# Rescheduling the Pool engine's embedding gathers and quarter stores among the per-tile diagonal and fold work

A Trainium2 kernel in raw Bass, reviewed for correctness before it was run.

## The reference

~~~python
import numpy as np
import jax
import jax.numpy as jnp
def _softmax(x, axis=-1):
    return jax.nn.softmax(x, axis=axis)
def _gelu(x):
    return jax.nn.gelu(x, approximate=True)
def _silu(x):
    return jax.nn.silu(x)
def _sigmoid(x):
    return jax.nn.sigmoid(x)
def _layernorm(x, axis=-1, eps=1e-05):
    m = jnp.mean(x, axis=axis, keepdims=True)
    v = jnp.var(x, axis=axis, keepdims=True)
    return (x - m) / jnp.sqrt(v + eps)
def _scatter_add(tgt, idx, src, axis=0):
    return tgt.at[idx].add(src)
def _segment_sum(src, seg, n):
    return jax.ops.segment_sum(src, seg, n)
kernel_name = 'mk_dlrm_tower_d1_rec_r8_05922e'
def setup_inputs(seed: int=0):
    np.random.seed(seed)
    _w = jnp.asarray
    def _rec_inputs():
        import jax
        import jax.numpy as jnp
        _tk = jax.random.key(seed)
        dense_ctx = jax.random.normal(jax.random.fold_in(_tk, 190), (512, 16), jnp.float32)
        ids = jnp.stack([jax.random.randint(jax.random.fold_in(_tk, 200 + f), (512,), 0, v, jnp.int32) for f, v in enumerate([125000, 125000, 125000, 12500, 12500, 12500, 125000, 12500, 125000, 12500, 1250, 12500, 125000, 1000, 12500, 125000, 12500, 125000, 125000, 125000, 125000, 125000, 125000, 125000, 1250, 1000, 1250, 1000, 1000, 12500, 12500, 1000, 1000, 1000, 1250, 1000, 1000, 1000, 12500])], axis=1)
        tbl_0 = 0.05 * jax.random.normal(jax.random.fold_in(_tk, 500 + 0), (125000, 16), jnp.float32)
        tbl_1 = 0.05 * jax.random.normal(jax.random.fold_in(_tk, 500 + 1), (125000, 16), jnp.float32)
        tbl_2 = 0.05 * jax.random.normal(jax.random.fold_in(_tk, 500 + 2), (125000, 16), jnp.float32)
        tbl_3 = 0.05 * jax.random.normal(jax.random.fold_in(_tk, 500 + 3), (12500, 16), jnp.float32)
        tbl_4 = 0.05 * jax.random.normal(jax.random.fold_in(_tk, 500 + 4), (12500, 16), jnp.float32)
        tbl_5 = 0.05 * jax.random.normal(jax.random.fold_in(_tk, 500 + 5), (12500, 16), jnp.float32)
        tbl_6 = 0.05 * jax.random.normal(jax.random.fold_in(_tk, 500 + 6), (125000, 16), jnp.float32)
        tbl_7 = 0.05 * jax.random.normal(jax.random.fold_in(_tk, 500 + 7), (12500, 16), jnp.float32)
        tbl_8 = 0.05 * jax.random.normal(jax.random.fold_in(_tk, 500 + 8), (125000, 16), jnp.float32)
        tbl_9 = 0.05 * jax.random.normal(jax.random.fold_in(_tk, 500 + 9), (12500, 16), jnp.float32)
        tbl_10 = 0.05 * jax.random.normal(jax.random.fold_in(_tk, 500 + 10), (1250, 16), jnp.float32)
        tbl_11 = 0.05 * jax.random.normal(jax.random.fold_in(_tk, 500 + 11), (12500, 16), jnp.float32)
        tbl_12 = 0.05 * jax.random.normal(jax.random.fold_in(_tk, 500 + 12), (125000, 16), jnp.float32)
        tbl_13 = 0.05 * jax.random.normal(jax.random.fold_in(_tk, 500 + 13), (1000, 16), jnp.float32)
        tbl_14 = 0.05 * jax.random.normal(jax.random.fold_in(_tk, 500 + 14), (12500, 16), jnp.float32)
        tbl_15 = 0.05 * jax.random.normal(jax.random.fold_in(_tk, 500 + 15), (125000, 16), jnp.float32)
        tbl_16 = 0.05 * jax.random.normal(jax.random.fold_in(_tk, 500 + 16), (12500, 16), jnp.float32)
        tbl_17 = 0.05 * jax.random.normal(jax.random.fold_in(_tk, 500 + 17), (125000, 16), jnp.float32)
        tbl_18 = 0.05 * jax.random.normal(jax.random.fold_in(_tk, 500 + 18), (125000, 16), jnp.float32)
        tbl_19 = 0.05 * jax.random.normal(jax.random.fold_in(_tk, 500 + 19), (125000, 16), jnp.float32)
        tbl_20 = 0.05 * jax.random.normal(jax.random.fold_in(_tk, 500 + 20), (125000, 16), jnp.float32)
        tbl_21 = 0.05 * jax.random.normal(jax.random.fold_in(_tk, 500 + 21), (125000, 16), jnp.float32)
        tbl_22 = 0.05 * jax.random.normal(jax.random.fold_in(_tk, 500 + 22), (125000, 16), jnp.float32)
        tbl_23 = 0.05 * jax.random.normal(jax.random.fold_in(_tk, 500 + 23), (125000, 16), jnp.float32)
        tbl_24 = 0.05 * jax.random.normal(jax.random.fold_in(_tk, 500 + 24), (1250, 16), jnp.float32)
        tbl_25 = 0.05 * jax.random.normal(jax.random.fold_in(_tk, 500 + 25), (1000, 16), jnp.float32)
        tbl_26 = 0.05 * jax.random.normal(jax.random.fold_in(_tk, 500 + 26), (1250, 16), jnp.float32)
        tbl_27 = 0.05 * jax.random.normal(jax.random.fold_in(_tk, 500 + 27), (1000, 16), jnp.float32)
        tbl_28 = 0.05 * jax.random.normal(jax.random.fold_in(_tk, 500 + 28), (1000, 16), jnp.float32)
        tbl_29 = 0.05 * jax.random.normal(jax.random.fold_in(_tk, 500 + 29), (12500, 16), jnp.float32)
        tbl_30 = 0.05 * jax.random.normal(jax.random.fold_in(_tk, 500 + 30), (12500, 16), jnp.float32)
        tbl_31 = 0.05 * jax.random.normal(jax.random.fold_in(_tk, 500 + 31), (1000, 16), jnp.float32)
        tbl_32 = 0.05 * jax.random.normal(jax.random.fold_in(_tk, 500 + 32), (1000, 16), jnp.float32)
        tbl_33 = 0.05 * jax.random.normal(jax.random.fold_in(_tk, 500 + 33), (1000, 16), jnp.float32)
        tbl_34 = 0.05 * jax.random.normal(jax.random.fold_in(_tk, 500 + 34), (1250, 16), jnp.float32)
        tbl_35 = 0.05 * jax.random.normal(jax.random.fold_in(_tk, 500 + 35), (1000, 16), jnp.float32)
        tbl_36 = 0.05 * jax.random.normal(jax.random.fold_in(_tk, 500 + 36), (1000, 16), jnp.float32)
        tbl_37 = 0.05 * jax.random.normal(jax.random.fold_in(_tk, 500 + 37), (1000, 16), jnp.float32)
        tbl_38 = 0.05 * jax.random.normal(jax.random.fold_in(_tk, 500 + 38), (12500, 16), jnp.float32)
        _rk = jax.random.fold_in(_tk, 7)
        W_top1 = 0.05 * jax.random.normal(jax.random.fold_in(_tk, 801), (400, 512), jnp.float32)
        W_top2 = 0.0441942 * jax.random.normal(jax.random.fold_in(_tk, 802), (512, 256), jnp.float32)
        W_top3 = 0.0625 * jax.random.normal(jax.random.fold_in(_tk, 803), (256, 1), jnp.float32)
        b_top1 = jnp.zeros((512,), jnp.float32)
        b_top2 = jnp.zeros((256,), jnp.float32)
        return (dense_ctx, ids, tbl_0, tbl_1, tbl_2, tbl_3, tbl_4, tbl_5, tbl_6, tbl_7, tbl_8, tbl_9, tbl_10, tbl_11, tbl_12, tbl_13, tbl_14, tbl_15, tbl_16, tbl_17, tbl_18, tbl_19, tbl_20, tbl_21, tbl_22, tbl_23, tbl_24, tbl_25, tbl_26, tbl_27, tbl_28, tbl_29, tbl_30, tbl_31, tbl_32, tbl_33, tbl_34, tbl_35, tbl_36, tbl_37, tbl_38, W_top1, b_top1, W_top2, b_top2, W_top3)
    dense_ctx, ids, tbl_0, tbl_1, tbl_2, tbl_3, tbl_4, tbl_5, tbl_6, tbl_7, tbl_8, tbl_9, tbl_10, tbl_11, tbl_12, tbl_13, tbl_14, tbl_15, tbl_16, tbl_17, tbl_18, tbl_19, tbl_20, tbl_21, tbl_22, tbl_23, tbl_24, tbl_25, tbl_26, tbl_27, tbl_28, tbl_29, tbl_30, tbl_31, tbl_32, tbl_33, tbl_34, tbl_35, tbl_36, tbl_37, tbl_38, W_top1, b_top1, W_top2, b_top2, W_top3 = _rec_inputs()
    def _L0_rec_setup():
        import jax, jax.numpy as jnp
        import numpy as np
        B, F0, D = (512, 39, 16)
        CIN = [128, 128, 128]
        def _cin_layer(X0, Xi, W, b):
            H = W.shape[0]
            F0_, Fi = (X0.shape[1], Xi.shape[1])
            Wr = W.reshape(H, F0_, Fi)
            return jnp.einsum('hjk,bjd,bkd->bhd', Wr, X0, Xi) + b[None, :, None]
        key = jax.random.key(seed)
        ks = jax.random.split(key, 4)
        x = jax.random.normal(ks[0], (B, F0, D), dtype=jnp.float32)
        fields = [F0] + CIN
        inp = {'embedded_features': x}
        for i in range(len(CIN)):
            cin = F0 * fields[i]
            cout = fields[i + 1]
            kw = jax.random.fold_in(ks[1], i)
            inp[f'W{i}'] = jax.random.normal(kw, (cout, cin), dtype=jnp.float32) / np.sqrt(cin)
            inp[f'b{i}'] = jnp.zeros((cout,), dtype=jnp.float32)
        return inp
    _L0_rec_all = _L0_rec_setup()
    _L0_rec_in = {k: v for k, v in _L0_rec_all.items() if k in ('W0', 'b0', 'W1', 'b1', 'W2', 'b2')}
    del _L0_rec_all
    return {'dense_ctx': dense_ctx, 'ids': ids, 'tbl_0': tbl_0, 'tbl_1': tbl_1, 'tbl_2': tbl_2, 'tbl_3': tbl_3, 'tbl_4': tbl_4, 'tbl_5': tbl_5, 'tbl_6': tbl_6, 'tbl_7': tbl_7, 'tbl_8': tbl_8, 'tbl_9': tbl_9, 'tbl_10': tbl_10, 'tbl_11': tbl_11, 'tbl_12': tbl_12, 'tbl_13': tbl_13, 'tbl_14': tbl_14, 'tbl_15': tbl_15, 'tbl_16': tbl_16, 'tbl_17': tbl_17, 'tbl_18': tbl_18, 'tbl_19': tbl_19, 'tbl_20': tbl_20, 'tbl_21': tbl_21, 'tbl_22': tbl_22, 'tbl_23': tbl_23, 'tbl_24': tbl_24, 'tbl_25': tbl_25, 'tbl_26': tbl_26, 'tbl_27': tbl_27, 'tbl_28': tbl_28, 'tbl_29': tbl_29, 'tbl_30': tbl_30, 'tbl_31': tbl_31, 'tbl_32': tbl_32, 'tbl_33': tbl_33, 'tbl_34': tbl_34, 'tbl_35': tbl_35, 'tbl_36': tbl_36, 'tbl_37': tbl_37, 'tbl_38': tbl_38, 'W_top1': W_top1, 'b_top1': b_top1, 'W_top2': W_top2, 'b_top2': b_top2, 'W_top3': W_top3, 'L0_rec_W0': _L0_rec_in['W0'], 'L0_rec_b0': _L0_rec_in['b0'], 'L0_rec_W1': _L0_rec_in['W1'], 'L0_rec_b1': _L0_rec_in['b1'], 'L0_rec_W2': _L0_rec_in['W2'], 'L0_rec_b2': _L0_rec_in['b2']}
def reference(dense_ctx, ids, tbl_0, tbl_1, tbl_2, tbl_3, tbl_4, tbl_5, tbl_6, tbl_7, tbl_8, tbl_9, tbl_10, tbl_11, tbl_12, tbl_13, tbl_14, tbl_15, tbl_16, tbl_17, tbl_18, tbl_19, tbl_20, tbl_21, tbl_22, tbl_23, tbl_24, tbl_25, tbl_26, tbl_27, tbl_28, tbl_29, tbl_30, tbl_31, tbl_32, tbl_33, tbl_34, tbl_35, tbl_36, tbl_37, tbl_38, W_top1, b_top1, W_top2, b_top2, W_top3, L0_rec_W0, L0_rec_b0, L0_rec_W1, L0_rec_b1, L0_rec_W2, L0_rec_b2):
    import jax
    import jax.numpy as jnp
    def _L0_rec_ref(embedded_features, W0, b0, W1, b1, W2, b2):
        import jax, jax.numpy as jnp
        import numpy as np
        B, F0, D = (512, 39, 16)
        CIN = [128, 128, 128]
        def _cin_layer(X0, Xi, W, b):
            H = W.shape[0]
            F0_, Fi = (X0.shape[1], Xi.shape[1])
            Wr = W.reshape(H, F0_, Fi)
            return jnp.einsum('hjk,bjd,bkd->bhd', Wr, X0, Xi) + b[None, :, None]
        X0 = embedded_features
        Ws = [(W0, b0), (W1, b1), (W2, b2)]
        Xi = X0
        res = []
        for W, b in Ws:
            Xi = _cin_layer(X0, Xi, W, b)
            res.append(Xi.sum(axis=2))
        return jnp.concatenate(res, axis=1)
    e = jnp.stack([tbl_0[ids[:, 0]], tbl_1[ids[:, 1]], tbl_2[ids[:, 2]], tbl_3[ids[:, 3]], tbl_4[ids[:, 4]], tbl_5[ids[:, 5]], tbl_6[ids[:, 6]], tbl_7[ids[:, 7]], tbl_8[ids[:, 8]], tbl_9[ids[:, 9]], tbl_10[ids[:, 10]], tbl_11[ids[:, 11]], tbl_12[ids[:, 12]], tbl_13[ids[:, 13]], tbl_14[ids[:, 14]], tbl_15[ids[:, 15]], tbl_16[ids[:, 16]], tbl_17[ids[:, 17]], tbl_18[ids[:, 18]], tbl_19[ids[:, 19]], tbl_20[ids[:, 20]], tbl_21[ids[:, 21]], tbl_22[ids[:, 22]], tbl_23[ids[:, 23]], tbl_24[ids[:, 24]], tbl_25[ids[:, 25]], tbl_26[ids[:, 26]], tbl_27[ids[:, 27]], tbl_28[ids[:, 28]], tbl_29[ids[:, 29]], tbl_30[ids[:, 30]], tbl_31[ids[:, 31]], tbl_32[ids[:, 32]], tbl_33[ids[:, 33]], tbl_34[ids[:, 34]], tbl_35[ids[:, 35]], tbl_36[ids[:, 36]], tbl_37[ids[:, 37]], tbl_38[ids[:, 38]]], axis=1)
    z = _L0_rec_ref(e, L0_rec_W0, L0_rec_b0, L0_rec_W1, L0_rec_b1, L0_rec_W2, L0_rec_b2)
    z = z.reshape(z.shape[0], -1)
    h = jnp.concatenate([z, dense_ctx], axis=1)
    h = jnp.maximum(h @ W_top1 + b_top1, 0.0)
    h = jnp.maximum(h @ W_top2 + b_top2, 0.0)
    y = h @ W_top3
    return y
_drawn_inputs = setup_inputs
def setup_inputs(seed=0):
    import zlib
    import numpy as np
    out = dict(_drawn_inputs(seed))
    spreads = {'b_top1': (0.0, 0.1),
     'b_top2': (0.0, 0.1),
     'L0_rec_b0': (0.0, 0.1),
     'L0_rec_b1': (0.0, 0.1),
     'L0_rec_b2': (0.0, 0.1)}
    factors = {'tbl_0': 8.0,
     'tbl_1': 6.311,
     'tbl_2': 5.347,
     'tbl_3': 7.092,
     'tbl_4': 8.0,
     'tbl_5': 8.0,
     'tbl_6': 8.0,
     'tbl_7': 6.921,
     'tbl_8': 8.0,
     'tbl_9': 8.0,
     'tbl_10': 8.0,
     'tbl_11': 6.361,
     'tbl_12': 8.0,
     'tbl_13': 8.0,
     'tbl_14': 4.308,
     'tbl_15': 5.997,
     'tbl_16': 8.0,
     'tbl_17': 8.0,
     'tbl_18': 8.0,
     'tbl_19': 6.028,
     'tbl_20': 7.17,
     'tbl_21': 8.0,
     'tbl_22': 8.0,
     'tbl_23': 8.0,
     'tbl_24': 8.0,
     'tbl_25': 7.184,
     'tbl_26': 5.78,
     'tbl_27': 8.0,
     'tbl_28': 8.0,
     'tbl_29': 8.0,
     'tbl_30': 6.985,
     'tbl_31': 6.124,
     'tbl_32': 8.0,
     'tbl_33': 6.159,
     'tbl_34': 8.0,
     'tbl_35': 7.858,
     'tbl_36': 8.0,
     'tbl_37': 6.918,
     'tbl_38': 8.0,
     'L0_rec_W0': 3.079}
    for name, (base, spread) in spreads.items():
        noise = np.random.default_rng([zlib.crc32(name.encode()), seed]).standard_normal(out[name].shape)
        drawn = base * np.exp(spread * noise) if base else spread * noise
        out[name] = jnp.asarray(drawn.astype(out[name].dtype))
    for name, factor in factors.items():
        out[name] = (out[name] * factor).astype(out[name].dtype)
    return out
~~~

## The kernel before

This version deadlocked:

~~~text
DeadlockException: Deadlock detected!
simulate(): machine quiescent with 6 timeline(s) still parked — deadlock:
  core 0 I-100: parked on SemWait { wait: SyncWait { sync_type: semaphore, id: 111, ant_name: Some("emb_stored1"), wait_mode: sem_ge_imm, wait_value: Some(16), wait_reg: None }, receive_overhead_ns: 0 }
  core 0 I-2187: parked on SemWait { wait: SyncWait { sync_type: semaphore, id: 118, ant_name: Some("x0_loaded"), wait_mode: sem_ge_reg, wait_value: None, wait_reg: Some("Activation_tmp_2183") }, receive_overhead_ns: 4 }
  core 0 I-2802: parked on SemWait { wait: SyncWait { sync_type: semaphore, id: 119, ant_name: Some("stack_hi"), wait_mode: sem_ge_reg, wait_value: None, wait_reg: Some("DVE_tmp_2799") }, receive_overhead_ns: 7 }
  core 0 I-3093: parked on SemWait { wait: SyncWait { sync_type: semaphore, id: 120, ant_name: Some("stack_lo"), wait_mode: sem_ge_reg, wait_value: None, wait_reg: Some("PE_tmp_1348") }, receive_overhead_ns: 12 }
  core 0 I-3118: parked on DeviceAcquire { device: Engine { engine: DVE, component: WAIT_STAGE }, role: OTHER, parts: DeviceParts { mask: 65535, mode: 0 } }
  core 0 I-502: parked on SemWait { wait: SyncWait { sync_type: semaphore, id: 131, ant_name: Some("act_scaled"), wait_mode: sem_ge_imm, wait_value: Some(87), wait_reg: None }, receive_overhead_ns: 8 }
  Core 0: SP waits for PL, PL waits for ACT, ACT waits for SP.
  The program has branches, so an instruction said to be still to come may never run.
[cut]
~~~

~~~python
from contextlib import ExitStack
import concourse.bass as bass
from concourse import mybir
B, F, D, H = 512, 39, 16, 128
P = 128
COLS = 512
TILES_PER_GROUP = COLS // P
GROUPS = B * D // COLS
TILES = GROUPS * TILES_PER_GROUP
GB = COLS // D
TB = P // D
QUARTERS = B // P
FD = F * D
J1 = F + 1
SHIFTS = F // 2 + 1
PER_BLOCK = P // F
BLOCKS = -(-SHIFTS // PER_BLOCK)
ROWS = [F * min(PER_BLOCK, SHIFTS - PER_BLOCK * b) for b in range(BLOCKS)]
PAIRS = PER_BLOCK * F
LO = 64
STACK = LO + F
UNITS = COLS // H
CHUNKS = -(-F // UNITS)
WIDTH = [min(UNITS, F - UNITS * c) for c in range(CHUNKS)]
T_BANKS = 5
ACT_CHUNKS = [0, 1, 3, 4, 6, 7, 9]
DVE_CHUNKS = [c for c in range(CHUNKS) if c not in ACT_CHUNKS]
NA, ND = len(ACT_CHUNKS), len(DVE_CHUNKS)
RED = 4
HR = H // RED
X0_COPIES = 5
W2_SLOT = 5
W2_LOADS = -(-F // W2_SLOT)
W2_SLOTS = 3
PIECES = [(0, 3), (3, 4)]
FOLD = 8
TOP1, TOP2 = 512, 256
M1, M2 = TOP1 // P, TOP2 // P
SEL_AT = [6 + 4 * b for b in range(BLOCKS)]
PAIR_AT = [9 + 4 * b for b in range(BLOCKS)]
SUM_AT = (3, 4, 6, 7)
def tower_program(nc, ids, tables, dense_t, pair_a, pair_b, w1, w2, b0, b1, b2,
                  top1, top_b1, top2, top_b2, top3, select, consts, out):
    f32, f32r, i32 = mybir.dt.float32, mybir.dt.float32r, mybir.dt.int32
    ALU = mybir.AluOpType
    ACT = mybir.ActivationFunctionType
    AX = mybir.AxisListType
    ctx = ExitStack()
    with ctx:
        def sb(name, shape, dt=f32):
            return ctx.enter_context(nc.sbuf_tensor(name, shape, dt))
        def pb(name, shape):
            return ctx.enter_context(nc.psum_tensor(name, shape, f32))
        def sem(name):
            return ctx.enter_context(nc.semaphore(name))
        idx = sb("idx", [P, QUARTERS * F], i32)
        emb = sb("emb", [P, 2, FD])
        emb_dram = nc.dram_tensor("emb_scratch", (B, FD), f32, kind="Internal").ap()
        rep = sb("rep", [PAIRS, COLS])
        raw = sb("raw", [STACK, COLS])
        stack = sb("stack", [STACK, COLS], f32r)
        x0t = sb("x0t", [P, TILES_PER_GROUP, J1])
        diag = sb("diag", [P, 2, TB, J1])
        pairs = sb("pairs", [PAIRS, 2, COLS])
        x1 = sb("x1", [P, COLS])
        x1_hi = sb("x1_hi", [P, COLS], f32r)
        x1_lo = sb("x1_lo", [P, COLS], f32r)
        prod = sb("prod", [P, 2, J1, H])
        x2 = sb("x2", [P, 2, H])
        G = sb("G", [P, J1, B])
        w1_hi = sb("w1_hi", [P, F * H], f32r)
        w1_lo = sb("w1_lo", [P, F * H], f32r)
        w2_ring = sb("w2_ring", [P, W2_SLOTS, W2_SLOT * H])
        w_pair = sb("w_pair", [PAIRS, BLOCKS, H])
        sel = sb("sel", [STACK, BLOCKS * PAIRS + J1], f32r)
        mask = sb("mask", [P, TB])
        z0 = sb("z0", [P, B])
        z2 = sb("z2", [P, B])
        dense = sb("dense", [D, B])
        bias = sb("bias", [P, 2 + M1 + M2])
        bias16 = sb("bias16", [P, 1])
        w3 = sb("w3", [P, M2])
        y = sb("y", [1, B])
        flat_g = G[:, :, :].rearrange("p j b -> p (j b)")
        w1_raw = flat_g[:, 0:F * H]
        at = F * H
        pair_a_raw = flat_g[0:PAIRS, at:at + BLOCKS * H]
        at += BLOCKS * H
        pair_b_raw = flat_g[0:PAIRS, at:at + BLOCKS * H]
        at += BLOCKS * H
        sel_raw = flat_g[0:STACK, at:at + BLOCKS * PAIRS + J1]
        flat_p = prod[:, :, :, :].rearrange("p a j h -> p (a j h)")
        wt1 = flat_p[:, 0:4 * TOP1].rearrange("p (c n) -> p c n", c=4)
        wt2 = flat_p[:, 4 * TOP1:4 * TOP1 + M1 * TOP2].rearrange("p (c n) -> p c n", c=M1)
        at = 4 * TOP1 + M1 * TOP2
        h1 = flat_p[:, at:at + M1 * B].rearrange("p (c n) -> p c n", c=M1)
        at += M1 * B
        h2 = flat_p[:, at:at + M2 * B].rearrange("p (c n) -> p c n", c=M2)
        t_bank = [pb(f"t_bank{i}", [P, COLS]) for i in range(T_BANKS)]
        sel_bank = pb("sel_bank", [P, COLS])
        x1_bank = pb("x1_bank", [P, COLS])
        small_bank = pb("small_bank", [P, COLS])
        g_psum = small_bank[:, 0:TB * J1].rearrange("p (b j) -> p b j", b=TB)
        x0t_psum = t_bank[(CHUNKS - 1) % T_BANKS][:, WIDTH[-1] * H:WIDTH[-1] * H + J1]
        ids_loaded = sem("ids_loaded")
        w_loaded = sem("w_loaded")
        small_loaded = sem("small_loaded")
        raw_zeroed = sem("raw_zeroed")
        ones_set = sem("ones_set")
        bias16_ready = sem("bias16_ready")
        gathered = [sem(f"gathered{q}") for q in range(QUARTERS)]
        emb_stored = [sem(f"emb_stored{q}") for q in range(QUARTERS)]
        w_split_hi = sem("w_split_hi")
        w_split_lo = sem("w_split_lo")
        sel_ready = sem("sel_ready")
        wpair_ready = sem("wpair_ready")
        x0_loaded = sem("x0_loaded")
        stack_hi = sem("stack_hi")
        stack_lo = sem("stack_lo")
        x0t_mm = sem("x0t_mm")
        x0t_ready = sem("x0t_ready")
        sel_mm = sem("sel_mm")
        pair_ready = sem("pair_ready")
        pair_mm = sem("pair_mm")
        x1_ready = sem("x1_ready")
        x1_hi_ready = sem("x1_hi_ready")
        x1_lo_ready = sem("x1_lo_ready")
        z0_ready = sem("z0_ready")
        t_mm = sem("t_mm")
        act_scaled = sem("act_scaled")
        dve_scaled = sem("dve_scaled")
        summed = sem("summed")
        folded = sem("folded")
        diag_ready = sem("diag_ready")
        g_mm = sem("g_mm")
        g_copied = sem("g_copied")
        w2_loaded = [sem(f"w2_loaded{i}") for i in range(W2_SLOTS)]
        w2_used = sem("w2_used")
        z2_ready = sem("z2_ready")
        top_loaded = sem("top_loaded")
        top_mm = sem("top_mm")
        h_ready = sem("h_ready")
        y_ready = sem("y_ready")
        y_stored = sem("y_stored")
        block = ctx.enter_context(nc.Block())
        def scaled_before(t, c):
            tile, chunk = (t, c - T_BANKS) if c >= T_BANKS else (t - 1, c - T_BANKS + CHUNKS)
            if chunk in ACT_CHUNKS:
                return act_scaled, tile * NA + (ACT_CHUNKS.index(chunk) + 1)
            return dve_scaled, tile * ND + (DVE_CHUNKS.index(chunk) + 1)
        @block.sync
        def _(sp):
            sp.dma_start(idx[:, :].rearrange("p (q f) -> p q f", q=QUARTERS),
                         ids.rearrange("(q p) f -> p q f", p=P)).then_inc(ids_loaded, 16)
            sp.dma_start(sel_raw, select).then_inc(w_loaded, 16)
            sp.dma_start(pair_a_raw, pair_a).then_inc(w_loaded, 16)
            sp.dma_start(pair_b_raw, pair_b).then_inc(w_loaded, 16)
            sp.dma_start(w1_raw, w1).then_inc(w_loaded, 16)
            for slot in range(2):
                sp.dma_start(prod[:, slot, F, :], b1.to_broadcast([P, H])).then_inc(small_loaded, 16)
            sp.dma_start(mask[:, :], consts).then_inc(small_loaded, 16)
            sp.dma_start(bias[:, 0:1], b0).then_inc(small_loaded, 16)
            sp.dma_start(bias[:, 1:2], b2).then_inc(small_loaded, 16)
            sp.dma_start(bias[:, 2:2 + M1], top_b1).then_inc(small_loaded, 16)
            sp.dma_start(bias[:, 2 + M1:], top_b2).then_inc(small_loaded, 16)
            sp.dma_start(w3[:, :], top3).then_inc(small_loaded, 16)
            sp.dma_start(dense[:, :], dense_t).then_inc(small_loaded, 16)
            for i in range(W2_SLOTS):
                sp.dma_start(w2_ring[:, i, :], w2[:, i * W2_SLOT * H:(i + 1) * W2_SLOT * H]).then_inc(w2_loaded[i], 16)
            sp.wait_ge(raw_zeroed, 1)
            def load_x0(g):
                src = emb_dram[bass.ds(g * GB, GB), :].rearrange("b (f d) -> f b d", d=D)
                for dst, row in ((rep, 0), (rep, F), (rep, 2 * F), (raw, 0), (raw, LO)):
                    sp.dma_start(dst[row:row + F, :].rearrange("f (b d) -> f b d", d=D), src).then_inc(x0_loaded, 16)
            for q in range(QUARTERS):
                sp.wait_ge(emb_stored[q], 16)
                if q == 0:
                    load_x0(0)
                with sp.Fori(max(q * GROUPS // QUARTERS, 1), (q + 1) * GROUPS // QUARTERS) as g:
                    sp.wait_ge(pair_ready, g * BLOCKS)
                    sp.wait_ge(stack_lo, g)
                    load_x0(g)
            sp.wait_ge(summed, TILES * RED)
            for c in range(3):
                sp.dma_start(wt1[:, c, :], top1[c * P:(c + 1) * P, :]).then_inc(top_loaded, 16)
            sp.dma_start(wt1[0:D, 3, :], top1[3 * P:3 * P + D, :]).then_inc(top_loaded, 16)
            sp.dma_start(wt2, top2.rearrange("(c p) n -> p c n", p=P)).then_inc(top_loaded, 16)
            for i in range(W2_SLOTS, W2_LOADS):
                n = min(W2_SLOT, F - i * W2_SLOT)
                sp.wait_ge(w2_used, i - W2_SLOTS + 1)
                sp.dma_start(w2_ring[:, i % W2_SLOTS, 0:n * H],
                             w2[:, i * W2_SLOT * H:(i * W2_SLOT + n) * H]).then_inc(w2_loaded[i % W2_SLOTS], 16)
            sp.wait_ge(y_ready, 1)
            sp.dma_start(out.rearrange("b o -> o b"), y[:, :]).then_inc(y_stored, 16)
            sp.wait_ge(y_stored, 16)
        @block.gpsimd
        def _(pool):
            pool.memset(raw[:, :], 0.0).then_inc(raw_zeroed, 1)
            pool.memset(x0t[:, :, :], 1.0).then_inc(ones_set, 1)
            pool.wait_ge(ids_loaded, 16)
            def gather(q, f):
                if q >= 2 and f == 0:
                    pool.wait_ge(emb_stored[q - 2], 16)
                pool.indirect_dma_start(
                    out=emb[:, q % 2, f * D:(f + 1) * D], out_offset=None, in_=tables[f],
                    in_offset=bass.IndirectOffsetOnAxis(ap=idx[:, q * F + f:q * F + f + 1], axis=0),
                ).then_inc(gathered[q], 16)
            def store(q):
                pool.wait_ge(gathered[q], 16 * F)
                pool.dma_start(emb_dram[q * P:(q + 1) * P, :], emb[:, q % 2, :]).then_inc(emb_stored[q], 16)
            def diagonal(t, slot, first):
                pool.wait_ge(x0t_ready, t + 1)
                if not first:
                    pool.wait_ge(g_mm, t - 1)
                pool.tensor_tensor(
                    diag[:, slot % 2, :, :],
                    x0t[:, slot:slot + 1, :].to_broadcast([P, TB, J1]),
                    mask[:, :].unsqueeze(2).to_broadcast([P, TB, J1]), ALU.mult).then_inc(diag_ready, 1)
            def fold(t, slot):
                ends = 2 * FOLD // UNITS
                pool.wait_ge(act_scaled, t * NA + sum(c < ends for c in ACT_CHUNKS))
                pool.wait_ge(dve_scaled, t * ND + sum(c < ends for c in DVE_CHUNKS))
                pool.tensor_tensor(prod[:, slot % 2, FOLD:2 * FOLD, :], prod[:, slot % 2, FOLD:2 * FOLD, :],
                                   prod[:, slot % 2, 0:FOLD, :], ALU.add).then_inc(folded, 1)
            for f in range(F):
                gather(0, f)
            store(0)
            pool.wait_ge(small_loaded, 16 * 9)
            per_quarter = TILES // QUARTERS
            share = -(-F // (per_quarter - 1))
            for q in range(QUARTERS - 1):
                for i in range(per_quarter):
                    for f in range(i * share, min((i + 1) * share, F)):
                        gather(q + 1, f)
                    if i == per_quarter - 1:
                        store(q + 1)
                    t = q * per_quarter + i
                    diagonal(t, t % TILES_PER_GROUP, t < 2)
                    fold(t, t)
            with pool.Fori(GROUPS - GROUPS // QUARTERS, GROUPS) as g:
                for s in range(TILES_PER_GROUP):
                    diagonal(g * TILES_PER_GROUP + s, s, False)
                    fold(g * TILES_PER_GROUP + s, s)
        @block.tensor
        def _(pe):
            def select_pairs(g, b):
                if b == 0:
                    pe.wait_ge(stack_lo, g + 1)
                if not (b == 0 and isinstance(g, int) and g == 0):
                    pe.wait_ge(pair_ready, g * BLOCKS + b)
                pe.matmul(sel_bank[0:ROWS[b], :], sel[:, b * PAIRS:b * PAIRS + ROWS[b]], stack[:, :],
                          start=True, stop=True).then_inc(sel_mm, 1)
            def pair_product(g, b):
                pe.wait_ge(pair_ready, g * BLOCKS + (b + 1))
                if b == 0 and not (isinstance(g, int) and g == 0):
                    pe.wait_ge(x1_ready, g)
                pe.matmul(x1_bank[:, :], w_pair[0:ROWS[b], b, :], pairs[0:ROWS[b], b % 2, :],
                          start=b == 0, stop=b == BLOCKS - 1).then_inc(pair_mm, 1)
            def transpose_x0(s):
                pe.matmul(x0t_psum, stack[:, s * P:(s + 1) * P], sel[:, BLOCKS * PAIRS:],
                          start=True, stop=True).then_inc(x0t_mm, 1)
            def g_product(t, slot):
                pe.wait_ge(summed, (t + 1) * RED)
                pe.wait_ge(diag_ready, t + 1)
                if not (isinstance(t, int) and t == 0):
                    pe.wait_ge(g_copied, t)
                pe.matmul(small_bank[:, 0:TB * J1], x2[:, slot % 2, :],
                          diag[:, slot % 2, :, :].rearrange("p b j -> p (b j)"),
                          start=True, stop=True).then_inc(g_mm, 1)
            def t_chunk(t, s, c, first_tile, last):
                if not (first_tile and c < T_BANKS):
                    pe.wait_ge(*scaled_before(t, c))
                if c == CHUNKS - 1 - T_BANKS:
                    pe.wait_ge(x0t_ready, TILES if last else t + TILES_PER_GROUP)
                if c == CHUNKS - 1 and not last:
                    transpose_x0(s)
                cols = slice(c * COLS, c * COLS + WIDTH[c] * H)
                acc = t_bank[c % T_BANKS][:, 0:WIDTH[c] * H]
                hi, lo = x1_hi[:, s * P:(s + 1) * P], x1_lo[:, s * P:(s + 1) * P]
                pe.matmul(acc, hi, w1_hi[:, cols], start=True, stop=False)
                pe.matmul(acc, hi, w1_lo[:, cols], start=False, stop=False)
                pe.matmul(acc, lo, w1_hi[:, cols], start=False, stop=True).then_inc(t_mm, 1)
            def group(g, first=False, last=False):
                for s in range(TILES_PER_GROUP):
                    t = g * TILES_PER_GROUP + s
                    pe.wait_ge(x1_lo_ready, g * len(PIECES) + (1 if s < 3 else 2))
                    for c in range(CHUNKS):
                        p = s * CHUNKS + c
                        t_chunk(t, s, c, first and s == 0, last)
                        if c == 5 and not (first and s < 2):
                            g_product(t - 2, s)
                        if not last:
                            if p in SEL_AT:
                                select_pairs(g + 1, SEL_AT.index(p))
                            if p in PAIR_AT:
                                pair_product(g + 1, PAIR_AT.index(p))
            pe.wait_ge(sel_ready, 1)
            pe.wait_ge(wpair_ready, 1)
            for b in range(BLOCKS):
                select_pairs(0, b)
                if b < TILES_PER_GROUP:
                    if b > 0:
                        pe.wait_ge(x0t_ready, b)
                    transpose_x0(b)
                if b > 0:
                    pair_product(0, b - 1)
            pair_product(0, BLOCKS - 1)
            pe.wait_ge(w_split_lo, 1)
            group(0, first=True)
            with pe.Fori(1, GROUPS - 1) as g:
                group(g)
            group(GROUPS - 1, last=True)
            g_product(TILES - 2, 0)
            g_product(TILES - 1, 1)
            pe.wait_ge(g_copied, TILES)
            for j in range(F):
                i, k = j // W2_SLOT, j % W2_SLOT
                if k == 0:
                    pe.wait_ge(w2_loaded[i % W2_SLOTS], 16 * (i // W2_SLOTS + 1))
                mm = pe.matmul(t_bank[0][:, :], w2_ring[:, i % W2_SLOTS, k * H:(k + 1) * H], G[:, j, :],
                               start=j == 0, stop=j == F - 1)
                if k == W2_SLOT - 1 or j == F - 1:
                    mm.then_inc(w2_used, 1)
            pe.wait_ge(top_loaded, 16 * 5)
            pe.wait_ge(z0_ready, GROUPS)
            feats = [z0[:, :], G[:, F, :], dense[:, :], z2[:, :]]
            weights = [(0, P), (1, P), (3, D), (2, P)]
            for m in range(M1):
                for n in range(3):
                    w, k = weights[n]
                    pe.matmul(t_bank[1 + m][:, :], wt1[0:k, w, m * P:(m + 1) * P], feats[n],
                              start=n == 0, stop=False)
            pe.wait_ge(z2_ready, 1)
            for m in range(M1):
                pe.matmul(t_bank[1 + m][:, :], wt1[:, 2, m * P:(m + 1) * P], feats[3],
                          start=False, stop=True).then_inc(top_mm, 1)
            for m in range(M2):
                for c in range(M1):
                    pe.wait_ge(h_ready, c + 1)
                    mm = pe.matmul((sel_bank, x1_bank)[m][:, :], wt2[:, c, m * P:(m + 1) * P], h1[:, c, :],
                                   start=c == 0, stop=c == M1 - 1)
                mm.then_inc(top_mm, 1)
            for m in range(M2):
                pe.wait_ge(h_ready, M1 + m + 1)
                mm = pe.matmul(small_bank[0:1, :], w3[:, m:m + 1], h2[:, m, :], start=m == 0, stop=m == M2 - 1)
            mm.then_inc(top_mm, 1)
        @block.scalar
        def _(act):
            def copy_x0t(g, s, first):
                t = g * TILES_PER_GROUP + s
                act.wait_ge(x0t_mm, t + 1)
                if not first:
                    prev = t - TILES_PER_GROUP
                    act.wait_ge(act_scaled, (prev + 1) * NA)
                    act.wait_ge(dve_scaled, (prev + 1) * ND)
                    act.wait_ge(diag_ready, prev + 1)
                act.activation(x0t[:, s, 0:F], x0t_psum[:, 0:F], ACT.Copy).then_inc(x0t_ready, 1)
            def split_x0_hi(g, first):
                act.wait_ge(x0_loaded, (g + 1) * (16 * X0_COPIES))
                if not first:
                    act.wait_ge(x0t_mm, g * TILES_PER_GROUP)
                    act.wait_ge(sel_mm, g * BLOCKS)
                act.activation(stack[:, :], raw[:, :], ACT.Copy).then_inc(stack_hi, 1)
            def bias_x1(g, first):
                act.wait_ge(pair_mm, (g + 1) * BLOCKS)
                if not first:
                    act.wait_ge(x1_lo_ready, g * len(PIECES))
                    act.wait_ge(z0_ready, g)
                act.activation(x1[:, :], x1_bank[:, :], ACT.Identity, bias=bias[:, 0:1]).then_inc(x1_ready, 1)
            def split_x1_hi(g, i, first):
                a, b = PIECES[i]
                act.wait_ge(x1_ready, g + 1)
                if not first:
                    act.wait_ge(t_mm, (g - 1) * (TILES_PER_GROUP * CHUNKS) + b * CHUNKS)
                act.activation(x1_hi[:, a * P:b * P], x1[:, a * P:b * P], ACT.Copy).then_inc(x1_hi_ready, 1)
            def copy_g(t, g, s):
                act.wait_ge(g_mm, t + 1)
                act.activation(G[:, :, bass.ds(g * GB + s * TB, TB)].rearrange("p j b -> p b j"),
                               g_psum, ACT.Copy).then_inc(g_copied, 1)
            def scale_chunk(t, s, c, first):
                act.wait_ge(t_mm, t * CHUNKS + (c + 1))
                if c == ACT_CHUNKS[0]:
                    act.wait_ge(x0t_ready, t + 1)
                    if not (first and s < 2):
                        act.wait_ge(summed, (t - 1) * RED)
                for u in range(WIDTH[c]):
                    j = c * UNITS + u
                    last = act.activation(prod[:, s % 2, j, :], t_bank[c % T_BANKS][:, u * H:(u + 1) * H],
                                          ACT.Copy, scale=x0t[:, s, j:j + 1])
                last.then_inc(act_scaled, 1)
            def group(g, first=False, last=False):
                for s in range(TILES_PER_GROUP):
                    t = g * TILES_PER_GROUP + s
                    for c in ACT_CHUNKS:
                        scale_chunk(t, s, c, first)
                        if s == 0 and c == 0:
                            split_x1_hi(g, 1, first)
                        if c == 1:
                            if s > 0 and not last:
                                copy_x0t(g + 1, s - 1, False)
                            if s == 0 and not first:
                                copy_x0t(g, TILES_PER_GROUP - 1, False)
                        if c == 6 and not (first and s < 2):
                            copy_g(t - 2, g if s >= 2 else g - 1, (s - 2) % TILES_PER_GROUP)
                        if not last:
                            if s == 0 and c == 1:
                                split_x0_hi(g + 1, False)
                            if s == 3 and c == 4:
                                bias_x1(g + 1, False)
                                split_x1_hi(g + 1, 0, False)
            act.wait_ge(w_loaded, 16 * 4)
            act.activation(sel[:, :], sel_raw, ACT.Copy).then_inc(sel_ready, 1)
            act.activation(w1_hi[:, :], w1_raw, ACT.Copy).then_inc(w_split_hi, 1)
            act.wait_ge(ones_set, 1)
            act.wait_ge(small_loaded, 16 * 9)
            split_x0_hi(0, True)
            for s in range(TILES_PER_GROUP):
                copy_x0t(0, s, True)
            bias_x1(0, True)
            split_x1_hi(0, 0, True)
            group(0, first=True)
            with act.Fori(1, GROUPS - 1) as g:
                group(g)
            group(GROUPS - 1, last=True)
            copy_g(TILES - 2, GROUPS - 1, 2)
            copy_g(TILES - 1, GROUPS - 1, 3)
            act.wait_ge(bias16_ready, 1)
            act.wait_ge(w2_used, W2_LOADS)
            act.activation(z2[:, :], t_bank[0][:, :], ACT.Identity, bias=bias16[:, 0:1]).then_inc(z2_ready, 1)
            for m in range(M1):
                act.wait_ge(top_mm, m + 1)
                act.activation(h1[:, m, :], t_bank[1 + m][:, :], ACT.Relu, bias=bias[:, 2 + m:3 + m]).then_inc(h_ready, 1)
            for m in range(M2):
                act.wait_ge(top_mm, M1 + m + 1)
                act.activation(h2[:, m, :], (sel_bank, x1_bank)[m][:, :], ACT.Relu,
                               bias=bias[:, 2 + M1 + m:3 + M1 + m]).then_inc(h_ready, 1)
            act.wait_ge(top_mm, M1 + M2 + 1)
            act.activation(y[:, :], small_bank[0:1, :], ACT.Copy).then_inc(y_ready, 1)
        @block.vector
        def _(dve):
            def split_x0_lo(g):
                dve.wait_ge(stack_hi, g + 1)
                dve.tensor_tensor(stack[LO:STACK, :], raw[LO:STACK, :], stack[LO:STACK, :],
                                  ALU.subtract).then_inc(stack_lo, 1)
            def form_pairs(g, b, first):
                dve.wait_ge(sel_mm, g * BLOCKS + (b + 1))
                if not (first and b < 2):
                    dve.wait_ge(pair_mm, g * BLOCKS + max(b - 1, 0))
                dve.tensor_tensor(pairs[0:ROWS[b], b % 2, :], sel_bank[0:ROWS[b], :], rep[0:ROWS[b], :],
                                  ALU.mult).then_inc(pair_ready, 1)
            def split_x1_lo(g, i):
                a, b = PIECES[i]
                dve.wait_ge(x1_hi_ready, g * len(PIECES) + (i + 1))
                dve.tensor_tensor(x1_lo[:, a * P:b * P], x1[:, a * P:b * P], x1_hi[:, a * P:b * P],
                                  ALU.subtract).then_inc(x1_lo_ready, 1)
            def sum_z0(g):
                dve.wait_ge(x1_ready, g + 1)
                dve.tensor_reduce(z0[:, bass.ds(g * GB, GB)],
                                  x1[:, :].rearrange("p (b d) -> p b d", d=D), AX.X, ALU.add)\
                   .then_inc(z0_ready, 1)
            def scale_chunk(t, s, c, first):
                dve.wait_ge(t_mm, t * CHUNKS + (c + 1))
                if c == DVE_CHUNKS[0]:
                    dve.wait_ge(x0t_ready, t + 1)
                    if not (first and s < 2):
                        dve.wait_ge(summed, (t - 1) * RED)
                j, n = c * UNITS, WIDTH[c]
                dve.tensor_tensor(prod[:, s % 2, j:j + n, :],
                                  t_bank[c % T_BANKS][:, 0:n * H].rearrange("p (j h) -> p j h", h=H),
                                  x0t[:, s, j:j + n].unsqueeze(2).to_broadcast([P, n, H]),
                                  ALU.mult).then_inc(dve_scaled, 1)
            def sum_over_j(t, slot, i, first):
                if i == 0:
                    dve.wait_ge(act_scaled, (t + 1) * NA)
                    dve.wait_ge(dve_scaled, (t + 1) * ND)
                    dve.wait_ge(folded, t + 1)
                    if not first:
                        dve.wait_ge(g_mm, t - 1)
                h = slice(i * HR, (i + 1) * HR)
                dve.tensor_reduce(x2[:, slot % 2, h], prod[:, slot % 2, FOLD:, h].rearrange("p j h -> p h j"),
                                  AX.X, ALU.add).then_inc(summed, 1)
            def group(g, first=False, last=False):
                for s in range(TILES_PER_GROUP):
                    t = g * TILES_PER_GROUP + s
                    for c in range(CHUNKS):
                        p = s * CHUNKS + c
                        if c in DVE_CHUNKS:
                            scale_chunk(t, s, c, first)
                        if not last:
                            if p in SEL_AT:
                                form_pairs(g + 1, SEL_AT.index(p), False)
                            if p == 2:
                                split_x0_lo(g + 1)
                            if p == 37:
                                split_x1_lo(g + 1, 0)
                            if p == 39:
                                sum_z0(g + 1)
                        if p == 2:
                            split_x1_lo(g, 1)
                        if c in SUM_AT and not (first and s == 0):
                            sum_over_j(t - 1, s + 1, SUM_AT.index(c), first and s < 3)
            dve.wait_ge(w_loaded, 16 * 4)
            dve.tensor_tensor(w_pair[:, :, :].rearrange("p c h -> p (c h)"), pair_a_raw, pair_b_raw,
                              ALU.add).then_inc(wpair_ready, 1)
            dve.wait_ge(w_split_hi, 1)
            dve.tensor_tensor(w1_lo[:, :], w1_raw, w1_hi[:, :], ALU.subtract).then_inc(w_split_lo, 1)
            dve.wait_ge(small_loaded, 16 * 9)
            dve.tensor_scalar(bias16[:, :], bias[:, 1:2], float(D), None, ALU.mult).then_inc(bias16_ready, 1)
            split_x0_lo(0)
            for b in range(BLOCKS):
                form_pairs(0, b, True)
            split_x1_lo(0, 0)
            sum_z0(0)
            group(0, first=True)
            with dve.Fori(1, GROUPS - 1) as g:
                group(g)
            group(GROUPS - 1, last=True)
            for i in range(RED):
                sum_over_j(TILES - 1, 1, i, False)
def kernel(**inputs):
    import numpy as np
    import concourse.bacc as _bacc
    from concourse.bass_utils import run_bass_kernel_spmd as _run
    w0 = np.asarray(inputs["L0_rec_W0"]).reshape(H, F, F)
    zero = np.zeros((F, H), w0.dtype)
    def shifted(w, first):
        wide = np.concatenate([w, w], axis=1).reshape(F * 2 * F, H)
        rows = [wide[s:s + (F - 1) * (2 * F + 1) + 1:2 * F + 1] for s in range(SHIFTS)]
        if not first:
            rows[0] = zero
        rows += [zero] * (BLOCKS * PER_BLOCK - SHIFTS)
        return np.ascontiguousarray(np.stack(rows).reshape(BLOCKS, PAIRS, H).transpose(1, 0, 2)).reshape(PAIRS, BLOCKS * H)
    def by_k(w):
        return np.ascontiguousarray(np.asarray(w).reshape(H, F, H).transpose(2, 1, 0)).reshape(H, F * H)
    select = np.zeros((STACK, BLOCKS * PAIRS + J1), np.float32)
    for row in (0, LO):
        for s in range(SHIFTS):
            for j in range(F):
                select[row + (j + s) % F, s * F + j] = 1.0
        for j in range(F):
            select[row + j, BLOCKS * PAIRS + j] = 1.0
    same = np.zeros((P, TB), np.float32)
    for p in range(P):
        same[p, p // D] = 1.0
    arrays = {
        "ids": np.ascontiguousarray(inputs["ids"]),
        "dense_t": np.ascontiguousarray(np.asarray(inputs["dense_ctx"]).T),
        "pair_a": shifted(w0.transpose(1, 2, 0), True),
        "pair_b": shifted(w0.transpose(2, 1, 0), False),
        "w1": by_k(inputs["L0_rec_W1"]),
        "w2": by_k(inputs["L0_rec_W2"]),
        "b0": np.asarray(inputs["L0_rec_b0"]).reshape(H, 1),
        "b1": np.asarray(inputs["L0_rec_b1"]).reshape(1, H),
        "b2": np.asarray(inputs["L0_rec_b2"]).reshape(H, 1),
        "top1": np.ascontiguousarray(inputs["W_top1"]),
        "top_b1": np.ascontiguousarray(np.asarray(inputs["b_top1"]).reshape(M1, P).T),
        "top2": np.ascontiguousarray(inputs["W_top2"]),
        "top_b2": np.ascontiguousarray(np.asarray(inputs["b_top2"]).reshape(M2, P).T),
        "top3": np.ascontiguousarray(np.asarray(inputs["W_top3"]).reshape(M2, P).T),
        "select": select,
        "consts": same,
    }
    for f in range(F):
        arrays[f"tbl_{f}"] = np.ascontiguousarray(inputs[f"tbl_{f}"])
    nc = _bacc.Bacc("TRN2", target_bir_lowering=False, num_devices=1)
    aps = {n: nc.dram_tensor(f"in_{n}", a.shape, mybir.dt.from_np(a.dtype), kind="ExternalInput").ap()
           for n, a in arrays.items()}
    out = nc.dram_tensor("out_y", (B, 1), mybir.dt.float32, kind="ExternalOutput").ap()
    tables = [aps.pop(f"tbl_{f}") for f in range(F)]
    tower_program(nc, tables=tables, out=out, **aps)
    r = _run(nc, [{f"in_{n}": a for n, a in arrays.items()}], core_ids=[0])
    return r.results[0]["out_y"]
~~~

## The change

The embedding rows of the later batch quarters are gathered on the Pool queue while the CIN tiles of earlier quarters are computed. The change replaces the fixed per-quarter share with one running count of issued gathers: it starts `AHEAD` gathers in front and grows by about five every two tiles. Each quarter's block is now written to the DRAM scratch right after tile `STORE_AT` of the quarter before it. The next group's X0 load should then find its rows stored before the Scalar engine asks for them.

~~~diff
--- before.py
+++ after.py
@@ -37,8 +37,10 @@
 TOP1, TOP2 = 512, 256
 M1, M2 = TOP1 // P, TOP2 // P
 SEL_AT = [6 + 4 * b for b in range(BLOCKS)]
 PAIR_AT = [9 + 4 * b for b in range(BLOCKS)]
+AHEAD = 15
+STORE_AT = 10
 SUM_AT = (3, 4, 6, 7)
 def tower_program(nc, ids, tables, dense_t, pair_a, pair_b, w1, w2, b0, b1, b2,
                   top1, top_b1, top2, top_b2, top3, select, consts, out):
     f32, f32r, i32 = mybir.dt.float32, mybir.dt.float32r, mybir.dt.int32
@@ -226,18 +228,18 @@
                 gather(0, f)
             store(0)
             pool.wait_ge(small_loaded, 16 * 9)
             per_quarter = TILES // QUARTERS
-            share = -(-F // (per_quarter - 1))
-            for q in range(QUARTERS - 1):
-                for i in range(per_quarter):
-                    for f in range(i * share, min((i + 1) * share, F)):
-                        gather(q + 1, f)
-                    if i == per_quarter - 1:
-                        store(q + 1)
-                    t = q * per_quarter + i
-                    diagonal(t, t % TILES_PER_GROUP, t < 2)
-                    fold(t, t)
+            done = 0
+            for t in range(TILES - per_quarter):
+                due = min(AHEAD + (5 * t + 1) // 2, (QUARTERS - 1) * F)
+                for n in range(done, due):
+                    gather(1 + n // F, n % F)
+                done = due
+                diagonal(t, t % TILES_PER_GROUP, t < 2)
+                fold(t, t)
+                if t % per_quarter == STORE_AT:
+                    store(1 + t // per_quarter)
             with pool.Fori(GROUPS - GROUPS // QUARTERS, GROUPS) as g:
                 for s in range(TILES_PER_GROUP):
                     diagonal(g * TILES_PER_GROUP + s, s, False)
                     fold(g * TILES_PER_GROUP + s, s)
~~~

## The check

The check is the build for the chip, then a run in the instruction-level simulator with its race detector on. The run must end, and the outputs must be finite and agree with the reference within bounds. The ways it can end:

A. it passes
B. a data race: two accesses to the same memory (SBUF, PSUM or DRAM) that nothing orders, a PSUM bank conflict among them
C. a semaphore race: a wait that different increments can meet, or an increment or clear that is not ordered with a wait and can change what the wait sees
D. deadlock or hang: instructions wait on each other for ever, whether the build finds the cycle, the simulator stops, or the run times out
E. NaN or inf turns up in an output or on the way
F. wrong values: finite, but they differ from the reference by more than the check allows
G. a read of memory that was never written or still holds another tile's data, or an access out of bounds
H. the build refuses the kernel: no space, an operand or instruction that the hardware rules do not allow, or a check of the builder such as low-precision accumulation
I. the chip stops the program with an error

## The review, before the run

The old deadlock fixes the requirement. Pool was parked on `act_scaled` >= 87 = 12*7+3, which is `fold(12)`. ACT was parked in `split_x0_hi(4)`, issued in tile 12 after chunk 1 and so before chunk 3. SP was parked on `emb_stored1`. Store q must therefore precede `fold(16q-4)` in Pool order: tiles 12, 28 and 44.

**New store positions.** `if t % per_quarter == STORE_AT` fires at t = 10, 26 and 42 and calls `store(1)`, `store(2)` and `store(3)`. All three come before the limits. Besides its prologue waits and `emb_stored[0]`, what Pool waits for up to `fold(10)` is `act_scaled` 73, `dve_scaled` 31, `x0t_ready` 11 and `g_mm` 9. The last is `g_product(8)`, after PE tile 10 chunk 5. None of these needs group 4's X0, so the cycle is broken. Quarters 2 and 3 repeat the argument 16 tiles later.

**Gathers issued before each store.** A store waits for 16*39, so all 39 gathers must already be issued.
- t=10: due = 15+51//2 = 40, at least 39.
- t=26: due = 15+131//2 = 80, at least 78.
- t=42: min(15+105, 117) = 117.

The margins are one, two and zero gathers, but sufficient. `1 + n // F, n % F` covers quarters 1 to 3 exactly once, and `range(TILES - per_quarter)` includes all three stores.

**Reuse of `emb`.** `gather(2, 0)` is n=39, issued at t=10 just before `store(1)`. It waits for `emb_stored[0]`, whose store was issued in the prologue. `gather(3, 0)` is n=78, issued at t=26 before `store(2)`. It waits for `emb_stored[1]`, issued at t=10. Later gathers follow these waits in Pool order. The gathers running ahead write the half that the pending store does not read.

**Scratch, `rep` and `raw`.** SP waits for `emb_stored[q]` before reading that quarter's rows, and quarters use disjoint rows. `load_x0(g)` waits for `pair_ready` g*7 and `stack_lo` g, so the readers of `rep` and `raw` have finished.

**DMA semaphores.** `gathered[q]` is awaited only at its full total. `x0_loaded` steps by 80, and the next five loads start only after `stack_lo`, which follows the previous `x0_loaded` wait. No partial count is mistaken for another.

**`x0t`, `diag`, `prod`.** `copy_x0t` waits for `act_scaled`, `dve_scaled` and `diag_ready` of the tile four earlier. `diagonal` waits for `g_mm` t-1. `fold` covers j 0..15, chunks 0..3, hence 3 ACT and 1 DVE increments. Reuse of `prod` waits for `summed` (t-1)*4, which follows `folded`. The final Pool loop handles tiles 48..63.

**PSUM.** `scaled_before` names the bank's previous chunk. `x0t_psum` shares bank 4 with chunk 9. ACT copies it after chunk 1 of the next tile, when chunk 9 is complete, and PE chunk 4 waits for `x0t_ready` t+4. The last group uses 64, which equals the 4+60 copies made. `small_bank`, `sel_bank` and `x1_bank` are guarded by `g_copied`, `pair_ready` and `x1_ready`.

**Aliases.** The raw weights inside `G` are read before `w_split_lo` and `wpair_ready`, which PE awaits before any `g_mm` lets ACT write `G`. Top weights enter `prod` after `summed` 256.

**Tail, never reached before.** `g_product` 62 and 63 and the matching `copy_g` calls complete 64. `w2_used` reaches 8 and `top_mm` reaches 7. Banks 0 to 4 are free once `summed` is 256.

**Values.** Shifts 0..19 cover each unordered pair of 39 fields once. The bias row enters the sum at j=39 and `bias16` is 16*b2. The hi/lo split drops only lo*lo. Every `G` column is written, the padding rows of `raw` are zeroed, and only 16 rows of `wt1[..., 3, :]` are read.

**Build.** Allocations are unchanged, and the previous version got as far as simulation.

The place deserving least trust is the tie between `AHEAD`, the gather rate and `STORE_AT`: t=42 has no spare gather, and a smaller rate would make Pool wait for gathers not yet issued. The numbers close it.

Chances: A 0.86, B 0.04, C 0.01, D 0.04, E 0.01, F 0.02, G 0.01, H 0.005, I 0.005.

Forecast: A.

## The result

The version passed the check.

## Why

The earlier run decides what had to change. It stopped with "SP waits for PL, PL waits for ACT, ACT waits for SP."

**Code order in the old version.** Pool was parked on `act_scaled` 87. `fold` asks for t*7+3, so this was `fold(12)`. Pool's `store(1)` came later, at i == 15 of the first trip over `q`.

On ACT, `split_x0_hi(g + 1, False)` comes after chunk 1 of a group's first tile and before chunk 3. In tile 12 that leaves `act_scaled` at 12*7+2 = 86. SP stood at `emb_stored1`, ahead of `load_x0(4)`. Pool therefore waited for ACT's third chunk, ACT for group 4's load, and SP for a store behind Pool's wait. The group number on ACT is inferred, because the log shows that wait value only as a register.

**Where the stores are now.** `if t % per_quarter == STORE_AT` puts them after `fold` of tiles 10, 26 and 42. The folds that must not come first are those of tiles 12, 28 and 44. Up to `fold(10)` Pool needs, besides its prologue waits and `emb_stored[0]`, at most `act_scaled` 73, `dve_scaled` 31, `x0t_ready` 11 and `g_mm` 9, and none of these needs group 4. By count, `STORE_AT` 11 would still be early enough, while 12 would put the store behind `fold(12)` and close the cycle again. Neither was run.

**Enough gathers before each store.** `store` waits for `16 * F`, which is 39 gathers, and Pool itself issues them.
- At t=10, `due` is 15+25 = 40, against 39 needed.
- At t=26 it is 15+65 = 80, against 78.
- At t=42 the formula gives 120, which `min` cuts to 117, against 117.

Against a smaller `AHEAD` or `STORE_AT` the first store is the tightest. With `STORE_AT` 9, `due` is 38 and Pool would wait for a gather that stands behind its own wait. `AHEAD` 13 gives 38 at t=10 and hangs in the same way. Neither was run.

**The two halves of `emb`.** `gather(2, 0)` is n=39, issued at t=10. It waits for `emb_stored[0]`, whose store is in the prologue. `gather(3, 0)` is n=78, issued at t=26. It waits for `emb_stored[1]`, whose store was issued at t=10. Later gathers of a quarter follow that wait in Pool's order. The gathers that run ahead of a store write the other half. The line `pool.wait_ge(emb_stored[q - 2], 16)` orders each reuse directly. By these positions other waits order it too: Pool passes `diagonal(0)` and `fold(12)` only after X0 loads that SP issues behind `emb_stored[0]` and `emb_stored[1]`. A version without the line was not run.

**Loads of X0.** SP waits for `emb_stored[q]` before reading a quarter's scratch rows. It waits for `pair_ready` and `stack_lo` before overwriting `rep` and `raw`. These lines did not change.

**Hand-over to the last loop.** `range(TILES - per_quarter)` ends at tile 47, and the `Fori` from group 12 starts at tile 48. All 117 gathers are issued by t=41.

**What is not settled.** The old run never reached the later groups or the dense tail, so only the pass speaks for them. It gives no numerical margin. It does not show how long Pool stands in each `store`, or whether the new schedule is faster than another safe one.

## On a chip

The page "Debugging Trainium Hangs" of the Trainium skill lists too many descriptors on the Pool queue as a cause of hangs; how many the 117 gathers issued among the tiles keep in flight there on a chip is not shown. Nothing shown tells whether the chip's float32r products match the simulator's closely enough for the hi/lo split.

## The review in hindsight

The forecast was right. The deciding step was to turn the old deadlock into a rule: "Store q must therefore precede `fold(16q-4)` in Pool order". The review then checked that 10, 26 and 42 come before 12, 28 and 44. Counting the gathers ahead of each store closed the opposite risk, a Pool that waits for its own later instructions.

There is one flaw, in a reason given. The review says "t=42 has no spare gather" where it names the place it trusts least. The zero comes from the cap in `min(AHEAD + (5 * t + 1) // 2, (QUARTERS - 1) * F)`: uncapped, the formula gives 120, three more than needed. Against a smaller `AHEAD` the tight place is t=10, with 40 against 39: at 13 it would fail at `store(1)`, while the last store would still have its 117. Against a smaller rate, which the review also names, t=42 is the tightest: 102 gathers over 42 tiles need about 2.43 a tile, while 24 over 10 need 2.4. The same numbers in the review show the margin of three if the cap is left out.

## What to carry to other kernels

When work on one in-order engine is moved to break a deadlock, write down the last instruction that may stand in front of it, and check every repetition against that limit. Then check the other side: of the things the moved instruction waits for, those that the same engine issues must stand ahead of it in that engine's order. Where a running count is capped, compute the margin without the cap, for each constant in turn, because reaching the cap can look like having nothing to spare.
